# Double-buffered quantised weight tile, squares kept in the silu tiles, and new semaphore counts for the square sum

A Trainium2 kernel in raw Bass, reviewed for correctness before it was run.

## The reference

~~~python
import numpy as np
import jax
import jax.numpy as jnp
def _softmax(x, axis=-1):
    return jax.nn.softmax(x, axis=axis)
def _gelu(x):
    return jax.nn.gelu(x, approximate=True)
def _silu(x):
    return jax.nn.silu(x)
def _sigmoid(x):
    return jax.nn.sigmoid(x)
def _layernorm(x, axis=-1, eps=1e-05):
    m = jnp.mean(x, axis=axis, keepdims=True)
    v = jnp.var(x, axis=axis, keepdims=True)
    return (x - m) / jnp.sqrt(v + eps)
def _scatter_add(tgt, idx, src, axis=0):
    return tgt.at[idx].add(src)
def _segment_sum(src, seg, n):
    return jax.ops.segment_sum(src, seg, n)
kernel_name = 'mk_xattn_ffn_d1_seqx_r4_6b01bd'
def setup_inputs(seed: int=0):
    np.random.seed(seed)
    _w = jnp.asarray
    def _rec_inputs():
        import jax
        import jax.numpy as jnp
        _rk = jax.random.key(seed)
        x = -0.0005207 + 1.001 * jax.random.normal(jax.random.fold_in(_rk, 1), (16, 128, 512), jnp.float32)
        _lenS = 128 - jax.random.randint(jax.random.fold_in(_rk, 7), (16,), 0, max(1, 128 // 4) + 1, jnp.int32)
        _lenS2 = 128 - jax.random.randint(jax.random.fold_in(_rk, 8), (16,), 0, max(1, 128 // 4) + 1, jnp.int32)
        _ctx_2048P = jax.random.normal(jax.random.fold_in(_rk, 11), (16, 16, 512), jnp.float32)
        _ctx_2048c = jax.random.dirichlet(jax.random.fold_in(_rk, 511), 0.3 * jnp.ones((16,), jnp.float32), (16, 128))
        _ctx_2048t = jnp.einsum('bsk,bkd->bsd', _ctx_2048c, _ctx_2048P)
        _ctx_2048t = _ctx_2048t * jax.lax.rsqrt(jnp.mean(jnp.square(_ctx_2048t)) + 1e-12) * 0.953939
        ctx_2048 = -0.000514642 + 1.00011 * (_ctx_2048t + 0.3 * jax.random.normal(jax.random.fold_in(_rk, 611), (16, 128, 512), jnp.float32))
        return (x, ctx_2048)
    x, ctx_2048 = _rec_inputs()
    def _L0_xattn_setup():
        import jax, jax.numpy as jnp
        import numpy as np
        from math import sqrt
        key = jax.random.key(seed)
        kq, kk, kv = jax.random.split(key, 3)
        B, D, N = (8, 128, 512)
        Q = jax.random.normal(kq, (B, D, N), dtype=jnp.float32)
        K = jax.random.normal(kk, (B, D, N), dtype=jnp.float32)
        V = jax.random.normal(kv, (B, D, N), dtype=jnp.float32)
        return {'Q': Q, 'K': K, 'V': V}
    _L0_xattn_all = _L0_xattn_setup()
    _L0_xattn_in = {k: v for k, v in _L0_xattn_all.items() if k in ()}
    del _L0_xattn_all
    def _L0_ffn_setup():
        import jax, jax.numpy as jnp
        import numpy as np
        GROUP_SIZE = 64
        def ternary_quant(w_fp32, g=GROUP_SIZE):
            w = w_fp32.astype(jnp.bfloat16)
            w_g = w.reshape(-1, g)
            scale = jnp.clip(jnp.mean(jnp.abs(w_g), axis=-1, keepdims=True), 1e-08, None)
            q = jnp.clip(jnp.round(w_g / scale), -1, 1)
            w_hat = (q * scale).reshape(w.shape)
            return w + jax.lax.stop_gradient(w_hat - w)
        def rms_norm(x):
            eps = jnp.finfo(x.dtype).eps.astype(jnp.float32)
            xf = x.astype(jnp.float32)
            inv = jax.lax.rsqrt(jnp.mean(xf * xf, axis=-1, keepdims=True) + eps)
            return (xf * inv).astype(x.dtype)
        key = jax.random.key(seed)
        k1, k2, k3 = jax.random.split(key, 3)
        B, S, D = (2, 512, 512)
        H = 4 * D
        x = jax.random.normal(k1, (B, S, D), dtype=jnp.float32).astype(jnp.bfloat16)
        w_gate_up = jax.random.normal(k2, (2 * H, D), dtype=jnp.float32) * 0.02
        w_proj = jax.random.normal(k3, (D, H), dtype=jnp.float32) * 0.02
        return {'x': x, 'w_gate_up': w_gate_up, 'w_proj': w_proj}
    _L0_ffn_all = _L0_ffn_setup()
    _L0_ffn_in = {k: v for k, v in _L0_ffn_all.items() if k in ('w_gate_up', 'w_proj')}
    del _L0_ffn_all
    return {'x': x, 'ctx_2048': ctx_2048, 'L0_ffn_w_gate_up': _L0_ffn_in['w_gate_up'], 'L0_ffn_w_proj': _L0_ffn_in['w_proj']}
def reference(x, ctx_2048, L0_ffn_w_gate_up, L0_ffn_w_proj):
    import jax
    import jax.numpy as jnp
    def _L0_xattn_ref(Q, K, V):
        import jax, jax.numpy as jnp
        import numpy as np
        from math import sqrt
        dk = Q.shape[1]
        x = jnp.einsum('bdn,bdm->bnm', Q, K) / sqrt(dk)
        score = jax.nn.sigmoid(x)
        out = jnp.einsum('bvn,bnm->bvm', V, score)
        return out
    def _L0_ffn_ref(x, w_gate_up, w_proj):
        import jax, jax.numpy as jnp
        import numpy as np
        GROUP_SIZE = 64
        def ternary_quant(w_fp32, g=GROUP_SIZE):
            w = w_fp32.astype(jnp.bfloat16)
            w_g = w.reshape(-1, g)
            scale = jnp.clip(jnp.mean(jnp.abs(w_g), axis=-1, keepdims=True), 1e-08, None)
            q = jnp.clip(jnp.round(w_g / scale), -1, 1)
            w_hat = (q * scale).reshape(w.shape)
            return w + jax.lax.stop_gradient(w_hat - w)
        def rms_norm(x):
            eps = jnp.finfo(x.dtype).eps.astype(jnp.float32)
            xf = x.astype(jnp.float32)
            inv = jax.lax.rsqrt(jnp.mean(xf * xf, axis=-1, keepdims=True) + eps)
            return (xf * inv).astype(x.dtype)
        wq_gu = ternary_quant(w_gate_up)
        gu = jnp.einsum('bsd,hd->bsh', x, wq_gu)
        gate, up = jnp.split(gu, 2, axis=-1)
        h = jax.nn.silu(gate) * up
        hn = rms_norm(h)
        wq_p = ternary_quant(w_proj)
        return jnp.einsum('bsh,dh->bsd', hn, wq_p)
    x = x + _L0_xattn_ref(_layernorm(x, axis=-1), ctx_2048, ctx_2048)
    x = x + _L0_ffn_ref(_layernorm(x, axis=-1), L0_ffn_w_gate_up, L0_ffn_w_proj)
    return x
_drawn_inputs = setup_inputs
def setup_inputs(seed=0):
    import zlib
    import numpy as np
    out = dict(_drawn_inputs(seed))
    spreads = {}
    factors = {}
    for name, (base, spread) in spreads.items():
        noise = np.random.default_rng([zlib.crc32(name.encode()), seed]).standard_normal(out[name].shape)
        drawn = base * np.exp(spread * noise) if base else spread * noise
        out[name] = jnp.asarray(drawn.astype(out[name].dtype))
    for name, factor in factors.items():
        out[name] = (out[name] * factor).astype(out[name].dtype)
    return out
~~~

## The kernel before

This version passed the check below.

~~~python
from contextlib import ExitStack
import concourse.bass as bass
from concourse import mybir
F32 = mybir.dt.float32
F32R = mybir.dt.float32r
F16 = mybir.dt.float16
BF16 = mybir.dt.bfloat16
U32 = mybir.dt.uint32
ALU = mybir.AluOpType
ACT = mybir.ActivationFunctionType
AX = mybir.AxisListType
P = 128
GROUP = 64
X_SCALE = 2048.0
BF16_1E8 = 1.0011717677116394e-08
LN_EPS = 1e-5
RMS_EPS = 2.0 ** -23
def wait(engine, semaphore, value):
    if isinstance(value, int) and value <= 0:
        return
    engine.wait_ge(semaphore, value)
def alone(engine, semaphore, value, made, count):
    engine.wait_ge(made, count)
    wait(engine, semaphore, value)
def row(tensor, i):
    if isinstance(i, int):
        return tensor[:, i, :]
    return tensor[:, bass.ds(i, 1), :].rearrange("p a n -> p (a n)")
def xattn_ffn(nc, x, ctx, w_gate_up, w_proj, out):
    B, S, D = x.shape
    H = w_proj.shape[1]
    KD = D // P
    HC = H // P
    TILES = B
    TPB = 4
    BLOCKS = TILES // TPB
    TOK = TPB * P
    W_COLS = 2 * D
    GPS = W_COLS // GROUP
    GU_STEPS = 2 * H // P // 2
    PER_J = 4
    NJ = HC // PER_J
    LAST = B - 1
    LN2_AT = B - TPB - 2
    assert S == P and D == 512 and H == 4 * D and GU_STEPS == B
    with ExitStack() as stack:
        def sb(name, shape, dt, at=stack):
            return at.enter_context(nc.sbuf_tensor(name, shape, dt))
        def psum(name, shape, dt):
            return stack.enter_context(nc.psum_tensor(name, shape, dt))
        def sem(name):
            return stack.enter_context(nc.semaphore(name))
        X1 = sb("X1", [P, TILES, D], F32)
        WT = sb("WT", [P, 2 * H // P, D], BF16)
        x2T = sb("x2T", [P, 2 * TPB, 2 * D], F16)
        normed = [sb(f"normed{i}", [P, D], F32) for i in range(2)]
        x2_parts = sb("x2_parts", [P, 2, D], F16)
        w_in = [sb(f"w_in{i}", [P, W_COLS], BF16) for i in range(2)]
        w_abs = sb("w_abs", [P, W_COLS], BF16)
        w_q = sb("w_q", [P, W_COLS], BF16)
        scale_b = sb("scale_b", [P, W_COLS], BF16)
        half_b = sb("half_b", [P, W_COLS], BF16)
        w_sum = sb("w_sum", [P, GPS], F32)
        w_scale = sb("w_scale", [P, GPS], BF16)
        ident = sb("ident", [P, P], F32)
        ident16 = sb("ident16", [P, P], F16)
        identb = sb("identb", [P, P], BF16)
        ones = sb("ones", [P, 1], F32)
        neg_half = sb("neg_half", [P, TPB], F32)
        stats = sb("stats", [P, 6], F32)
        mean_var = [sb(f"mean_var{i}", [P, 2], F32) for i in range(2)]
        var_eps = [sb(f"var_eps{i}", [P, 1], F32) for i in range(2)]
        rstd = [sb(f"rstd{i}", [P, 1], F32) for i in range(2)]
        stats2 = sb("stats2", [P, 6], F32)
        mean_var2 = sb("mean_var2", [P, 2], F32)
        var_eps2 = sb("var_eps2", [P, 1], F32)
        rstd2 = sb("rstd2", [P, 1], F32)
        mean_sq = sb("mean_sq", [P, TPB], F32)
        inv_rms = sb("inv_rms", [P, TPB], F32)
        with ExitStack() as phase1:
            C = [sb(f"C{i}", [P, D], F32, phase1) for i in range(2)]
            scores = [sb(f"scores{i}", [P, KD, D], F32, phase1) for i in range(2)]
            VT = [sb(f"VT{i}", [P, D], F32, phase1) for i in range(2)]
            q_hi = [sb(f"q_hi{i}", [P, D], F32R, phase1) for i in range(2)]
            q_lo = [sb(f"q_lo{i}", [P, D], F32R, phase1) for i in range(2)]
            k_hi = [sb(f"k_hi{i}", [P, D], F32R, phase1) for i in range(2)]
            k_lo = [sb(f"k_lo{i}", [P, D], F32R, phase1) for i in range(2)]
            x2_early = sb("x2_early", [P, D], F32, phase1)
        with ExitStack() as phase2:
            h_hi = sb("h_hi", [P, HC, TOK], F32R, phase2)
            h_lo = sb("h_lo", [P, HC, TOK], F32R, phase2)
            WpT = sb("WpT", [P, HC, D], F32R, phase2)
            silu = [sb(f"silu{i}", [P, TOK], F32, phase2) for i in range(2)]
            h = [sb(f"h{i}", [P, TOK], F32, phase2) for i in range(2)]
            h_sq = sb("h_sq", [P, TOK], F32, phase2)
            sq_acc = sb("sq_acc", [P, TOK], F32, phase2)
        pair = [psum(f"pair{i}", [P, 2, D], F32) for i in range(2)]
        acc = [psum(f"acc{i}", [P, D], F32) for i in range(2)]
        w_bank = psum("w_bank", [P, 2 * D], BF16)
        x_bank = psum("x_bank", [P, 2 * D], F16)
        attn_out, vt_bank = acc
        ss_bank = w_bank[:, 0:2 * TPB].bitcast(F32)
        x_in = [sem(f"x_in{i}") for i in range(2)]
        ctx_in = [sem(f"ctx_in{i}") for i in range(2)]
        wt_in = [sem(f"wt_in{i}") for i in range(2)]
        out_done = sem("out_done")
        ident_made, consts_made, idents_cast = sem("ident_made"), sem("consts_made"), sem("idents_cast")
        s_stats, var_ready, rstd_ready, q_ready = sem("s_stats"), sem("var_ready"), sem("rstd_ready"), sem("q_ready")
        kh_ready, qh_ready, kl_ready, ql_ready = sem("kh_ready"), sem("qh_ready"), sem("kl_ready"), sem("ql_ready")
        vt_done, vt_ready = sem("vt_done"), sem("vt_ready")
        qk_done, sig_ready, av_done, res_ready = sem("qk_done"), sem("sig_ready"), sem("av_done"), sem("res_ready")
        wsum_ready, wscale_ready, wabs_ready, wb_ready, w_step, w_quant = (
            sem("wsum_ready"), sem("wscale_ready"), sem("wabs_ready"), sem("wb_ready"), sem("w_step"), sem("w_quant"))
        wt_done, wt_ready = sem("wt_done"), sem("wt_ready")
        s_stats2, var2_ready, rstd2_ready, x2_ready = sem("s_stats2"), sem("var2_ready"), sem("rstd2_ready"), sem("x2_ready")
        x2h_ready, x2l_ready, xt_done, xt_ready = sem("x2h_ready"), sem("x2l_ready"), sem("xt_done"), sem("xt_ready")
        gate_done, up_done, silu_ready, h_ready = sem("gate_done"), sem("up_done"), sem("silu_ready"), sem("h_ready")
        hh_ready, hl_ready, sq_ready, acc_ready = sem("hh_ready"), sem("hl_ready"), sem("sq_ready"), sem("acc_ready")
        ss_done, ms_ready, inv_ready = sem("ss_done"), sem("ms_ready"), sem("inv_ready")
        proj_done, out_ready = sem("proj_done"), sem("out_ready")
        FREE = 2
        def ln2_slot(b):
            return isinstance(b, int) and LN2_AT <= b < LN2_AT + TPB
        def batch(dram, b):
            if isinstance(b, int):
                return dram[b]
            return dram[bass.ds(b, 1)].rearrange("a s d -> (a s) d")
        wg_rows = w_gate_up.rearrange("(n t p) d -> n p t d", t=2, p=P)
        wp_rows = w_proj.rearrange("(j p) (f c) -> f j p c", p=P, c=W_COLS)
        WP_STEPS = wp_rows.shape[0] * wp_rows.shape[1]
        STEPS = GU_STEPS + WP_STEPS
        block = stack.enter_context(nc.Block())
        @block.sync
        def _(sp):
            def load(b, p):
                if not isinstance(b, int) or b >= 2:
                    sp.wait_ge(var_ready, b - 1)
                sp.dma_start(row(X1, b), batch(x, b)).then_inc(x_in[p], 16)
                if not isinstance(b, int) or b >= 2:
                    sp.wait_ge(kl_ready, b - 1)
                    sp.wait_ge(vt_done, b - 1)
                sp.dma_start(C[p][:, :], batch(ctx, b)).then_inc(ctx_in[p], 16)
            load(0, 0)
            load(1, 1)
            with sp.Fori(1, B // 2) as i:
                for p in range(2):
                    load(i * 2 + p, p)
            with sp.Fori(0, TILES) as t:
                sp.wait_ge(out_ready, t + 1)
                sp.dma_start(batch(out, t), row(X1, t)).then_inc(out_done, 16)
            sp.wait_ge(out_done, 16 * TILES)
        @block.gpsimd
        def _(pool):
            def load_w(n, p):
                wait(pool, w_quant, n - 1)
                src = wg_rows[n] if isinstance(n, int) else wg_rows[bass.ds(n, 1)].rearrange("a p t d -> (a p) t d")
                pool.dma_start(w_in[p][:, :].rearrange("p (t d) -> p t d", t=2), src).then_inc(wt_in[p], 16)
            def load_wp(j, f):
                wait(pool, w_quant, j * 2 + (GU_STEPS + f - 1))
                src = wp_rows[f, j] if isinstance(j, int) else wp_rows[f, bass.ds(j, 1)].rearrange("a p c -> (a p) c")
                pool.dma_start(w_in[f][:, :], src).then_inc(wt_in[f], 16)
            def rstd_of(b, p):
                pool.wait_ge(var_ready, b + 1)
                nc.gpsimd.tensor_tensor(rstd[p][:, :], var_eps[p][:, :], neg_half[:, 0:1], ALU.pow).then_inc(rstd_ready, 1)
            def low_parts(b, p):
                wait(pool, qk_done, 2 * (b - 1))
                pool.wait_ge(kh_ready, b + 1)
                nc.gpsimd.tensor_tensor(k_lo[p][:, :], C[p][:, :], k_hi[p][:, :].bitcast(F32),
                                        ALU.subtract).then_inc(kl_ready, 1)
                pool.wait_ge(qh_ready, b + 1)
                nc.gpsimd.tensor_tensor(q_lo[p][:, :], normed[p][:, :], q_hi[p][:, :].bitcast(F32),
                                        ALU.subtract).then_inc(ql_ready, 1)
            def rstd2_of(t):
                pool.wait_ge(var2_ready, t + 1)
                nc.gpsimd.tensor_tensor(rstd2[:, :], var_eps2[:, :], neg_half[:, 0:1], ALU.pow).then_inc(rstd2_ready, 1)
            def x2_low(t, rows):
                pool.wait_ge(x2h_ready, t + 1)
                nc.gpsimd.tensor_tensor(x2_parts[:, 1, :], rows[:, :], x2_parts[:, 0, :],
                                        ALU.subtract).then_inc(x2l_ready, 1)
            load_w(0, 0)
            load_w(1, 1)
            nc.gpsimd.memset(ident[:, :], 0.0).then_inc(ident_made, 1)
            pool.wait_ge(ident_made, 1)
            nc.gpsimd.affine_select(out=ident[:, :], in_=ident[:, :], compare_op=ALU.not_equal, fill=1.0, base=0,
                                    pattern=[[-1, P]], channel_multiplier=1).then_inc(ident_made, 1)
            pool.wait_ge(consts_made, 2)
            rstd_of(0, 0)
            low_parts(0, 0)
            rstd_of(1, 1)
            def slot(b, p):
                if not isinstance(b, int) or b + 1 <= LAST:
                    low_parts(b + 1, 1 - p)
                if not isinstance(b, int) or b + 2 <= LAST:
                    rstd_of(b + 2, p)
                if ln2_slot(b):
                    rstd2_of(b - LN2_AT)
                if not isinstance(b, int) or b + 2 < GU_STEPS:
                    load_w(b + 2, p)
                else:
                    load_wp(0, p)
                if ln2_slot(b):
                    x2_low(b - LN2_AT, x2_early)
            slot(0, 0)
            slot(1, 1)
            with pool.Fori(1, LN2_AT // 2) as i:
                slot(i * 2, 0)
                slot(i * 2 + 1, 1)
            for b in range(LN2_AT, B):
                slot(b, b % 2)
            load_wp(1, 0)
            def ffn_block(b):
                first = isinstance(b, int) and b == 0
                last = isinstance(b, int) and b == BLOCKS - 1
                alone(pool, ss_done, b, consts_made, 2)
                nc.gpsimd.memset(sq_acc[:, :], 0.0).then_inc(acc_ready, 1)
                def chunks(j, odd=False, even=False):
                    for cc in range(PER_J):
                        g = b * HC + j * PER_J + cc
                        if first:
                            pool.wait_ge(hh_ready, g + 1)
                            nc.gpsimd.tensor_tensor(row(h_lo, j * PER_J + cc), h[cc % 2][:, :],
                                                    row(h_hi, j * PER_J + cc).bitcast(F32),
                                                    ALU.subtract).then_inc(hl_ready, 1)
                        pool.wait_ge(sq_ready, g + 1)
                        pool.wait_ge(acc_ready, g + b + 1)
                        nc.gpsimd.tensor_tensor(sq_acc[:, :], sq_acc[:, :], h_sq[:, :], ALU.add).then_inc(acc_ready, 1)
                        if cc == 0 and not last:
                            rstd2_of((b + 1) * TPB + j)
                        if cc == 1 and odd:
                            load_wp(j + 1, 1)
                        if cc == 1 and not last:
                            x2_low((b + 1) * TPB + j, normed[0])
                        if cc == 3 and even:
                            load_wp(j + 2, 0)
                if first:
                    with pool.Fori(0, NJ - 2) as j:
                        chunks(j, True, True)
                    chunks(NJ - 2, True)
                    chunks(NJ - 1)
                else:
                    with pool.Fori(0, NJ) as j:
                        chunks(j)
                pool.wait_ge(ms_ready, b + 1)
                nc.gpsimd.tensor_tensor(inv_rms[:, :], mean_sq[:, :], neg_half[:, :], ALU.pow).then_inc(inv_ready, 1)
            ffn_block(0)
            with pool.Fori(1, BLOCKS - 1) as b:
                ffn_block(b)
            ffn_block(BLOCKS - 1)
        @block.scalar
        def _(act):
            def kq_high(b, p, landed):
                wait(act, qk_done, 2 * (b - 1))
                act.wait_ge(ctx_in[p], landed)
                nc.scalar.activation(k_hi[p][:, :], C[p][:, :], ACT.Copy).then_inc(kh_ready, 1)
                act.wait_ge(q_ready, b + 1)
                nc.scalar.activation(q_hi[p][:, :], normed[p][:, :], ACT.Copy).then_inc(qh_ready, 1)
            def spread_scales(n):
                act.wait_ge(wscale_ready, n + 1)
                wait(act, w_step, n * 4 - 2)
                s = w_scale[:, :].unsqueeze(2).broadcast_to([P, GPS, GROUP])
                nc.scalar.activation(half_b[:, :].rearrange("p (g e) -> p g e", e=GROUP), s, ACT.Copy,
                                     scale=0.5).then_inc(wb_ready, 1)
                nc.scalar.activation(scale_b[:, :].rearrange("p (g e) -> p g e", e=GROUP), s,
                                     ACT.Copy).then_inc(wb_ready, 1)
            def wt_out(n):
                act.wait_ge(wt_done, n + 1)
                dst = WT[:, bass.ds(n * 2, 2), :] if not isinstance(n, int) else WT[:, 2 * n:2 * n + 2, :]
                nc.scalar.activation(dst.rearrange("p a n -> p (a n)"), w_bank[:, :], ACT.Copy).then_inc(wt_ready, 1)
            def x2_high(t, rows):
                act.wait_ge(x2_ready, t + 1)
                wait(act, xt_done, t)
                nc.scalar.activation(x2_parts[:, 0, :], rows[:, :], ACT.Copy).then_inc(x2h_ready, 1)
            def xt_out(t, at):
                act.wait_ge(xt_done, t + 1)
                nc.scalar.activation(row(x2T, at), x_bank[:, :], ACT.Copy).then_inc(xt_ready, 1)
            kq_high(0, 0, 16)
            spread_scales(0)
            def slot(b, p, half):
                if not isinstance(b, int) or b + 1 <= LAST:
                    kq_high(b + 1, 1 - p, 16 * (half + 1 + p))
                act.wait_ge(vt_done, b + 1)
                wait(act, av_done, b - 1)
                nc.scalar.activation(VT[p][:, :], vt_bank[:, :], ACT.Copy).then_inc(vt_ready, 1)
                for i in range(2):
                    act.wait_ge(qk_done, b * 2 + i + 1)
                    nc.scalar.activation(scores[p][:, 2 * i:2 * i + 2, :], pair[i][:, :, :], ACT.Sigmoid,
                                         scale=float(S) ** -0.5).then_inc(sig_ready, 1)
                spread_scales(b + 1)
                if not isinstance(b, int) or b >= 1:
                    wt_out(b - 1)
                if isinstance(b, int) and ln2_slot(b - 1):
                    xt_out(b - 1 - LN2_AT, b - 1 - LN2_AT)
                if ln2_slot(b):
                    x2_high(b - LN2_AT, x2_early)
            slot(0, 0, 0)
            slot(1, 1, 0)
            with act.Fori(1, LN2_AT // 2) as i:
                slot(i * 2, 0, i)
                slot(i * 2 + 1, 1, i)
            for b in range(LN2_AT, B):
                slot(b, b % 2, b // 2)
            wt_out(LAST)
            spread_scales(GU_STEPS + 1)
            def ffn_block(b, at_next):
                first = isinstance(b, int) and b == 0
                last = isinstance(b, int) and b == BLOCKS - 1
                def chunks(j, more=False):
                    for cc in range(PER_J):
                        g = b * HC + j * PER_J + cc
                        p = cc % 2
                        act.wait_ge(gate_done, g + 1)
                        nc.scalar.activation(silu[p][:, :], pair[p][:, 0, :], ACT.Silu,
                                             scale=1.0 / X_SCALE).then_inc(silu_ready, 1)
                        if first and cc in (1, 3):
                            wp_out(j, cc // 2)
                        act.wait_ge(h_ready, g + 1 + FREE)
                        act.wait_ge(acc_ready, g + b + 1)
                        nc.scalar.activation(h_sq[:, :], h[p][:, :], ACT.Square).then_inc(sq_ready, 1)
                        if more and cc in (1, 3):
                            spread_scales(j * 2 + (GU_STEPS + 2 + cc // 2))
                        if cc == 1 and not last:
                            x2_high((b + 1) * TPB + j, normed[0])
                        if cc == 3 and not last:
                            xt_out((b + 1) * TPB + j, at_next * TPB + j)
                if first:
                    with act.Fori(0, NJ - 1) as j:
                        chunks(j, True)
                    chunks(NJ - 1)
                else:
                    with act.Fori(0, NJ) as j:
                        chunks(j)
            def wp_out(j, f):
                act.wait_ge(wt_done, j * 2 + (GU_STEPS + f + 1))
                dst = WpT[:, 8 * f:8 * f + 8, bass.ds(j * P, P)]
                nc.scalar.activation(dst, w_bank[:, :].rearrange("p (c d) -> p c d", d=P), ACT.Copy).then_inc(wt_ready, 1)
            ffn_block(0, 1)
            with act.Fori(1, BLOCKS - 1) as b:
                ffn_block(b, b - 1)
            ffn_block(BLOCKS - 1, 0)
        @block.vector
        def _(dve):
            def ln1_stats(b, p, landed):
                dve.wait_ge(x_in[p], landed)
                nc.vector.bn_stats(stats[:, :], row(X1, b)).then_inc(s_stats, 1)
                dve.wait_ge(s_stats, b * 2 + 1)
            def ln1_variance(b, p):
                nc.vector.bn_aggr(mean_var[p][:, :], stats[:, :]).then_inc(s_stats, 1)
                dve.wait_ge(s_stats, b * 2 + 2)
                nc.vector.tensor_scalar(var_eps[p][:, :], mean_var[p][:, 1:2], LN_EPS, None,
                                        ALU.add).then_inc(var_ready, 1)
            def ln1_apply(b, p):
                dve.wait_ge(rstd_ready, b + 1)
                wait(dve, ql_ready, b - 1)
                nc.vector.tensor_scalar(normed[p][:, :], row(X1, b), mean_var[p][:, 0:1], rstd[p][:, :],
                                        ALU.subtract, ALU.mult).then_inc(q_ready, 1)
            def residual(b):
                dve.wait_ge(av_done, b + 1)
                nc.vector.tensor_tensor(row(X1, b), row(X1, b), attn_out[:, :], ALU.add).then_inc(res_ready, 1)
            def group_scales(n, p, landed):
                dve.wait_ge(wt_in[p], landed)
                nc.vector.tensor_reduce(w_sum[:, :], w_in[p][:, :].rearrange("p (g e) -> p g e", e=GROUP), AX.X, ALU.add,
                                        apply_absolute_value=True).then_inc(wsum_ready, 1)
            def round_scales(n):
                dve.wait_ge(wsum_ready, n + 1)
                wait(dve, wb_ready, n * 2)
                nc.vector.tensor_scalar(w_scale[:, :], w_sum[:, :], 1.0 / GROUP, BF16_1E8, ALU.mult,
                                        ALU.max).then_inc(wscale_ready, 1)
            def magnitudes(n, p):
                wait(dve, w_quant, n)
                nc.vector.tensor_scalar(w_abs[:, :].bitcast(U32), w_in[p][:, :].bitcast(U32), 0x7FFF7FFF, None,
                                        ALU.bitwise_and).then_inc(wabs_ready, 1)
            def q_mask(n):
                wait(dve, wt_done, n)
                dve.wait_ge(wb_ready, n * 2 + 1)
                dve.wait_ge(wabs_ready, n + 1)
                nc.vector.tensor_tensor(w_q[:, :], w_abs[:, :], half_b[:, :], ALU.is_gt).then_inc(w_step, 1)
            def q_hat(n):
                dve.wait_ge(wb_ready, n * 2 + 2)
                dve.wait_ge(w_step, n * 4 + 1)
                nc.vector.tensor_tensor(w_q[:, :], w_q[:, :], scale_b[:, :], ALU.mult).then_inc(w_step, 1)
            def q_minus(n):
                dve.wait_ge(w_step, n * 4 + 2)
                nc.vector.tensor_tensor(w_q[:, :], w_q[:, :], w_abs[:, :], ALU.subtract).then_inc(w_step, 1)
            def q_plus(n):
                dve.wait_ge(w_step, n * 4 + 3)
                nc.vector.tensor_tensor(w_q[:, :], w_q[:, :], w_abs[:, :], ALU.add).then_inc(w_step, 1)
            def q_sign(n, p):
                dve.wait_ge(w_step, n * 4 + 4)
                nc.vector.scalar_tensor_tensor(w_q[:, :].bitcast(U32), w_in[p][:, :].bitcast(U32), 0x80008000,
                                               w_q[:, :].bitcast(U32), ALU.bitwise_and,
                                               ALU.bitwise_or).then_inc(w_quant, 1)
            def ln2_stats(t):
                wait(dve, rstd2_ready, t)
                nc.vector.bn_stats(stats2[:, :], row(X1, t)).then_inc(s_stats2, 1)
                dve.wait_ge(s_stats2, t * 2 + 1)
            def ln2_variance(t):
                nc.vector.bn_aggr(mean_var2[:, :], stats2[:, :]).then_inc(s_stats2, 1)
                dve.wait_ge(s_stats2, t * 2 + 2)
                nc.vector.tensor_scalar(var_eps2[:, :], mean_var2[:, 1:2], X_SCALE ** -2, LN_EPS * X_SCALE ** -2,
                                        ALU.mult, ALU.add).then_inc(var2_ready, 1)
            def ln2_apply(t, rows):
                dve.wait_ge(rstd2_ready, t + 1)
                wait(dve, x2l_ready, t)
                nc.vector.tensor_scalar(rows[:, :], row(X1, t), mean_var2[:, 0:1], rstd2[:, :],
                                        ALU.subtract, ALU.mult).then_inc(x2_ready, 1)
            nc.vector.memset(ones[:, :], 1.0).then_inc(consts_made, 1)
            nc.vector.memset(neg_half[:, :], -0.5).then_inc(consts_made, 1)
            ln1_stats(0, 0, 16)
            ln1_variance(0, 0)
            dve.wait_ge(ident_made, 2)
            nc.vector.tensor_copy(ident16[:, :], ident[:, :]).then_inc(idents_cast, 1)
            nc.vector.tensor_copy(identb[:, :], ident[:, :]).then_inc(idents_cast, 1)
            ln1_apply(0, 0)
            ln1_stats(1, 1, 16)
            ln1_variance(1, 1)
            group_scales(0, 0, 16)
            round_scales(0)
            magnitudes(0, 0)
            def slot(b, p, half):
                if not isinstance(b, int) or b + 1 <= LAST:
                    ln1_apply(b + 1, 1 - p)
                if not isinstance(b, int) or b >= 2:
                    residual(b - 2)
                q_mask(b)
                ahead = not isinstance(b, int) or b + 2 <= LAST
                if ahead:
                    ln1_stats(b + 2, p, 16 * (half + 2))
                q_hat(b)
                if ahead:
                    ln1_variance(b + 2, p)
                if ln2_slot(b):
                    ln2_stats(b - LN2_AT)
                q_minus(b)
                if ln2_slot(b):
                    ln2_variance(b - LN2_AT)
                q_plus(b)
                group_scales(b + 1, 1 - p, 16 * (half + 1 + p))
                q_sign(b, p)
                round_scales(b + 1)
                magnitudes(b + 1, 1 - p)
                if ln2_slot(b):
                    ln2_apply(b - LN2_AT, x2_early)
            slot(0, 0, 0)
            slot(1, 1, 0)
            with dve.Fori(1, LN2_AT // 2) as i:
                slot(i * 2, 0, i)
                slot(i * 2 + 1, 1, i)
            for b in range(LN2_AT, B):
                slot(b, b % 2, b // 2)
            residual(LAST - 1)
            n = GU_STEPS
            q_mask(n)
            q_hat(n)
            q_minus(n)
            q_plus(n)
            group_scales(n + 1, 1, 16 * ((n + 1) // 2 + 1))
            q_sign(n, 0)
            round_scales(n + 1)
            magnitudes(n + 1, 1)
            residual(LAST)
            dve.wait_ge(sig_ready, 2 * B)
            dve.sem_inc(h_ready, FREE)
            dve.sem_inc(hl_ready, FREE)
            def ffn_block(b):
                first = isinstance(b, int) and b == 0
                last = isinstance(b, int) and b == BLOCKS - 1
                def chunks(j, odd=False, even=False):
                    for cc in range(PER_J):
                        c = j * PER_J + cc
                        g = b * HC + j * PER_J + cc
                        p = cc % 2
                        n = j * 2 + (GU_STEPS + 1 + cc // 2)
                        step = (odd, odd, even, even)[cc]
                        more = step and (cc < 2 and even or cc >= 2)
                        f = 1 - cc // 2
                        if cc == 0 and not last:
                            ln2_stats((b + 1) * TPB + j)
                        dve.wait_ge(silu_ready, g + 1)
                        dve.wait_ge(up_done, g + 1)
                        dve.wait_ge(hl_ready, g + 1)
                        nc.vector.tensor_tensor(h[p][:, :], silu[p][:, :], pair[p][:, 1, :], ALU.mult).then_inc(h_ready, 1)
                        if step and p == 0:
                            q_mask(n)
                        if step and p == 1:
                            q_sign(n, f)
                        if cc == 0 and not last:
                            ln2_variance((b + 1) * TPB + j)
                        dve.wait_ge(h_ready, g + 1 + FREE)
                        nc.vector.tensor_copy(row(h_hi, c), h[p][:, :]).then_inc(hh_ready, 1)
                        if cc == 1 and not last:
                            ln2_apply((b + 1) * TPB + j, normed[0])
                        if not first:
                            dve.wait_ge(hh_ready, g + 1)
                            nc.vector.tensor_tensor(row(h_lo, c), h[p][:, :], row(h_hi, c).bitcast(F32),
                                                    ALU.subtract).then_inc(hl_ready, 1)
                        if step and p == 0:
                            q_hat(n)
                            q_minus(n)
                            q_plus(n)
                        if step and p == 1 and more:
                            group_scales(n + 1, 1 - f, j * 16 + 16 * ((GU_STEPS + 2 + cc // 2) // 2 + 1))
                            magnitudes(n + 1, 1 - f)
                            round_scales(n + 1)
                if first:
                    with dve.Fori(0, NJ - 1) as j:
                        chunks(j, True, True)
                    chunks(NJ - 1, True)
                else:
                    with dve.Fori(0, NJ) as j:
                        chunks(j)
                dve.wait_ge(ss_done, b + 1)
                nc.vector.tensor_scalar(mean_sq[:, :], ss_bank, 1.0 / H, RMS_EPS * X_SCALE ** 2,
                                        ALU.mult, ALU.add).then_inc(ms_ready, 1)
                dve.wait_ge(inv_ready, b + 1)
                for u in range(TPB):
                    t = b * TPB + u
                    dve.wait_ge(proj_done, t + 1)
                    nc.vector.scalar_tensor_tensor(row(X1, t), acc[u % 2][:, :], inv_rms[:, u:u + 1], row(X1, t),
                                                   ALU.mult, ALU.add).then_inc(out_ready, 1)
            ffn_block(0)
            with dve.Fori(1, BLOCKS - 1) as b:
                ffn_block(b)
            ffn_block(BLOCKS - 1)
        @block.tensor
        def _(pe):
            def transpose_ctx(b, p, landed):
                pe.wait_ge(ctx_in[p], landed)
                wait(pe, vt_ready, b)
                for n in range(KD):
                    last = nc.tensor.transpose(vt_bank[:, n * P:(n + 1) * P], C[p][:, n * P:(n + 1) * P], ident[:, :])
                last.then_inc(vt_done, 1)
            def qk(b, p):
                pe.wait_ge(kl_ready, b + 1)
                pe.wait_ge(ql_ready, b + 1)
                for i in range(2):
                    wait(pe, sig_ready, b * 2 + i - 1)
                    for r in range(2):
                        n = slice((2 * i + r) * P, (2 * i + r + 1) * P)
                        for a, (left, right) in enumerate(((q_hi, k_hi), (q_hi, k_lo), (q_lo, k_hi))):
                            last = nc.tensor.matmul(pair[i][:, r, :], left[p][:, n], right[p][:, :],
                                                    start=(a == 0), stop=(a == 2))
                    last.then_inc(qk_done, 1)
            def transpose_w(n):
                pe.wait_ge(w_quant, n + 1)
                wait(pe, wt_ready, n)
                for k in range(W_COLS // P):
                    last = nc.tensor.transpose(w_bank[:, k * P:(k + 1) * P], w_q[:, k * P:(k + 1) * P], identb[:, :])
                last.then_inc(wt_done, 1)
            def attend(b, p):
                pe.wait_ge(sig_ready, b * 2 + 2)
                pe.wait_ge(vt_ready, b + 1)
                wait(pe, res_ready, b)
                for n in range(KD):
                    last = nc.tensor.matmul(attn_out[:, :], VT[p][:, n * P:(n + 1) * P], scores[p][:, n, :],
                                            start=(n == 0), stop=(n == KD - 1))
                last.then_inc(av_done, 1)
            def transpose_x2(t):
                pe.wait_ge(x2l_ready, t + 1)
                wait(pe, xt_ready, t)
                for part in range(2):
                    for k in range(KD):
                        at = (part * KD + k) * P
                        last = nc.tensor.transpose(x_bank[:, at:at + P], x2_parts[:, part, k * P:(k + 1) * P],
                                                   ident16[:, :])
                last.then_inc(xt_done, 1)
            def slot(b, p, half):
                transpose_ctx(b, p, 16 * (half + 1))
                qk(b, p)
                if not isinstance(b, int) or b >= 1:
                    transpose_w(b - 1)
                    attend(b - 1, 1 - p)
                    if ln2_slot(b):
                        transpose_x2(b - LN2_AT)
            pe.wait_ge(ident_made, 2)
            pe.wait_ge(idents_cast, 2)
            slot(0, 0, 0)
            slot(1, 1, 0)
            with pe.Fori(1, LN2_AT // 2) as i:
                slot(i * 2, 0, i)
                slot(i * 2 + 1, 1, i)
            for b in range(LN2_AT, B):
                slot(b, b % 2, b // 2)
            transpose_w(LAST)
            attend(LAST, 1)
            def ffn_block(b, at):
                first = isinstance(b, int) and b == 0
                last_block = isinstance(b, int) and b == BLOCKS - 1
                with pe.Fori(0, NJ) as j:
                    pe.wait_ge(xt_ready, b * TPB + TPB)
                    for cc in range(PER_J):
                        g = b * HC + j * PER_J + cc
                        p = cc % 2
                        pe.wait_ge(h_ready, g + (FREE - 1))
                        for side, done in ((0, gate_done), (1, up_done)):
                            w = row(WT, j * PER_J + (side * HC + cc))
                            for k in range(KD):
                                for part in range(2):
                                    n = (part * KD + k) * P
                                    rows = (x2T[:, at * TPB:(at + 1) * TPB, n:n + P] if isinstance(at, int)
                                            else x2T[:, bass.ds(at * TPB, TPB), n:n + P])
                                    last = nc.tensor.matmul(pair[p][:, side, :], w[:, k * P:(k + 1) * P], rows,
                                                            start=(k == 0 and part == 0),
                                                            stop=(k == KD - 1 and part == 1))
                            last.then_inc(done, 1)
                        if first and cc in (0, 2):
                            transpose_w(j * 2 + (GU_STEPS + cc // 2))
                        if cc == 2 and not last_block:
                            transpose_x2((b + 1) * TPB + j)
                if first:
                    pe.wait_ge(wt_ready, STEPS)
                for u in range(TPB):
                    wait(pe, out_ready, b * TPB + (u - 1))
                    for c in range(HC):
                        if u == 0:
                            pe.wait_ge(hl_ready, b * HC + (c + 1 + FREE))
                        for part, rows in enumerate((h_hi, h_lo)):
                            last = nc.tensor.matmul(acc[u % 2][:, :], rows[:, c, u * P:(u + 1) * P], WpT[:, c, :],
                                                    start=(c == 0 and part == 0), stop=(c == HC - 1 and part == 1))
                    last.then_inc(proj_done, 1)
                    if u == 0:
                        pe.wait_ge(acc_ready, b * (HC + 1) + (HC + 1))
                        wait(pe, ms_ready, b)
                        for v in range(TPB):
                            ss = nc.tensor.matmul(ss_bank[:, v:v + 1], sq_acc[:, v * P:(v + 1) * P], ones[:, :],
                                                  start=True, stop=True)
                        ss.then_inc(ss_done, 1)
            pe.wait_ge(wt_ready, GU_STEPS)
            ffn_block(0, 0)
            with pe.Fori(1, BLOCKS - 1) as b:
                ffn_block(b, b * -1 + 2)
            ffn_block(BLOCKS - 1, 1)
def kernel(x, ctx_2048, L0_ffn_w_gate_up, L0_ffn_w_proj):
    import numpy as np
    import concourse.bacc as bacc
    from concourse.bass_utils import run_bass_kernel_spmd
    nc = bacc.Bacc("TRN2", target_bir_lowering=False, num_devices=1)
    arrays, args = {}, []
    for name, a in (("x", x), ("ctx", ctx_2048), ("w_gate_up", L0_ffn_w_gate_up), ("w_proj", L0_ffn_w_proj)):
        arrays[name] = np.ascontiguousarray(a)
        args.append(nc.dram_tensor(name, arrays[name].shape, mybir.dt.from_np(arrays[name].dtype),
                                   kind="ExternalInput").ap())
    args.append(nc.dram_tensor("out", arrays["x"].shape, F32, kind="ExternalOutput").ap())
    xattn_ffn(nc, *args)
    return run_bass_kernel_spmd(nc, [arrays], core_ids=[0]).results[0]["out"]
~~~

## The change

The quantised weight tile `w_q` becomes a pair, so VectorE can quantise the next weight step while TensorE is still transposing the previous one. SBUF use stays level because `h_sq` is dropped: ScalarE writes each square back into the silu tile that the product has just consumed, and GpSimd adds it from there. The zeroing of `sq_acc` now counts `ZEROED` = 2 on `acc_ready`, so the wait that frees a silu tile is positive from the first chunk on. In the attention slots, ScalarE also drains the weight transposes before it spreads the next scales.

~~~diff
--- before.py
+++ after.py
@@ -56,9 +56,9 @@
         normed = [sb(f"normed{i}", [P, D], F32) for i in range(2)]
         x2_parts = sb("x2_parts", [P, 2, D], F16)
         w_in = [sb(f"w_in{i}", [P, W_COLS], BF16) for i in range(2)]
         w_abs = sb("w_abs", [P, W_COLS], BF16)
-        w_q = sb("w_q", [P, W_COLS], BF16)
+        w_q = [sb(f"w_q{i}", [P, W_COLS], BF16) for i in range(2)]
         scale_b = sb("scale_b", [P, W_COLS], BF16)
         half_b = sb("half_b", [P, W_COLS], BF16)
         w_sum = sb("w_sum", [P, GPS], F32)
         w_scale = sb("w_scale", [P, GPS], BF16)
@@ -91,9 +91,8 @@
             h_lo = sb("h_lo", [P, HC, TOK], F32R, phase2)
             WpT = sb("WpT", [P, HC, D], F32R, phase2)
             silu = [sb(f"silu{i}", [P, TOK], F32, phase2) for i in range(2)]
             h = [sb(f"h{i}", [P, TOK], F32, phase2) for i in range(2)]
-            h_sq = sb("h_sq", [P, TOK], F32, phase2)
             sq_acc = sb("sq_acc", [P, TOK], F32, phase2)
         pair = [psum(f"pair{i}", [P, 2, D], F32) for i in range(2)]
         acc = [psum(f"acc{i}", [P, D], F32) for i in range(2)]
         w_bank = psum("w_bank", [P, 2 * D], BF16)
@@ -117,8 +116,9 @@
         gate_done, up_done, silu_ready, h_ready = sem("gate_done"), sem("up_done"), sem("silu_ready"), sem("h_ready")
         hh_ready, hl_ready, sq_ready, acc_ready = sem("hh_ready"), sem("hl_ready"), sem("sq_ready"), sem("acc_ready")
         ss_done, ms_ready, inv_ready = sem("ss_done"), sem("ms_ready"), sem("inv_ready")
         proj_done, out_ready = sem("proj_done"), sem("out_ready")
+        ZEROED = 2
         FREE = 2
         def ln2_slot(b):
             return isinstance(b, int) and LN2_AT <= b < LN2_AT + TPB
         def batch(dram, b):
@@ -211,9 +211,9 @@
             def ffn_block(b):
                 first = isinstance(b, int) and b == 0
                 last = isinstance(b, int) and b == BLOCKS - 1
                 alone(pool, ss_done, b, consts_made, 2)
-                nc.gpsimd.memset(sq_acc[:, :], 0.0).then_inc(acc_ready, 1)
+                nc.gpsimd.memset(sq_acc[:, :], 0.0).then_inc(acc_ready, ZEROED)
                 def chunks(j, odd=False, even=False):
                     for cc in range(PER_J):
                         g = b * HC + j * PER_J + cc
                         if first:
@@ -221,10 +221,10 @@
                             nc.gpsimd.tensor_tensor(row(h_lo, j * PER_J + cc), h[cc % 2][:, :],
                                                     row(h_hi, j * PER_J + cc).bitcast(F32),
                                                     ALU.subtract).then_inc(hl_ready, 1)
                         pool.wait_ge(sq_ready, g + 1)
-                        pool.wait_ge(acc_ready, g + b + 1)
-                        nc.gpsimd.tensor_tensor(sq_acc[:, :], sq_acc[:, :], h_sq[:, :], ALU.add).then_inc(acc_ready, 1)
+                        pool.wait_ge(acc_ready, g + (b + 1) * ZEROED)
+                        nc.gpsimd.tensor_tensor(sq_acc[:, :], sq_acc[:, :], silu[cc % 2][:, :], ALU.add).then_inc(acc_ready, 1)
                         if cc == 0 and not last:
                             rstd2_of((b + 1) * TPB + j)
                         if cc == 1 and odd:
                             load_wp(j + 1, 1)
@@ -284,11 +284,11 @@
                 for i in range(2):
                     act.wait_ge(qk_done, b * 2 + i + 1)
                     nc.scalar.activation(scores[p][:, 2 * i:2 * i + 2, :], pair[i][:, :, :], ACT.Sigmoid,
                                          scale=float(S) ** -0.5).then_inc(sig_ready, 1)
-                spread_scales(b + 1)
                 if not isinstance(b, int) or b >= 1:
                     wt_out(b - 1)
+                spread_scales(b + 1)
                 if isinstance(b, int) and ln2_slot(b - 1):
                     xt_out(b - 1 - LN2_AT, b - 1 - LN2_AT)
                 if ln2_slot(b):
                     x2_high(b - LN2_AT, x2_early)
@@ -308,15 +308,15 @@
                     for cc in range(PER_J):
                         g = b * HC + j * PER_J + cc
                         p = cc % 2
                         act.wait_ge(gate_done, g + 1)
+                        act.wait_ge(acc_ready, g + (b * ZEROED + 1))
                         nc.scalar.activation(silu[p][:, :], pair[p][:, 0, :], ACT.Silu,
                                              scale=1.0 / X_SCALE).then_inc(silu_ready, 1)
                         if first and cc in (1, 3):
                             wp_out(j, cc // 2)
                         act.wait_ge(h_ready, g + 1 + FREE)
-                        act.wait_ge(acc_ready, g + b + 1)
-                        nc.scalar.activation(h_sq[:, :], h[p][:, :], ACT.Square).then_inc(sq_ready, 1)
+                        nc.scalar.activation(silu[p][:, :], h[p][:, :], ACT.Square).then_inc(sq_ready, 1)
                         if more and cc in (1, 3):
                             spread_scales(j * 2 + (GU_STEPS + 2 + cc // 2))
                         if cc == 1 and not last:
                             x2_high((b + 1) * TPB + j, normed[0])
@@ -368,27 +368,27 @@
             def magnitudes(n, p):
                 wait(dve, w_quant, n)
                 nc.vector.tensor_scalar(w_abs[:, :].bitcast(U32), w_in[p][:, :].bitcast(U32), 0x7FFF7FFF, None,
                                         ALU.bitwise_and).then_inc(wabs_ready, 1)
-            def q_mask(n):
-                wait(dve, wt_done, n)
+            def q_mask(n, p):
+                wait(dve, wt_done, n - 1)
                 dve.wait_ge(wb_ready, n * 2 + 1)
                 dve.wait_ge(wabs_ready, n + 1)
-                nc.vector.tensor_tensor(w_q[:, :], w_abs[:, :], half_b[:, :], ALU.is_gt).then_inc(w_step, 1)
-            def q_hat(n):
+                nc.vector.tensor_tensor(w_q[p][:, :], w_abs[:, :], half_b[:, :], ALU.is_gt).then_inc(w_step, 1)
+            def q_hat(n, p):
                 dve.wait_ge(wb_ready, n * 2 + 2)
                 dve.wait_ge(w_step, n * 4 + 1)
-                nc.vector.tensor_tensor(w_q[:, :], w_q[:, :], scale_b[:, :], ALU.mult).then_inc(w_step, 1)
-            def q_minus(n):
+                nc.vector.tensor_tensor(w_q[p][:, :], w_q[p][:, :], scale_b[:, :], ALU.mult).then_inc(w_step, 1)
+            def q_minus(n, p):
                 dve.wait_ge(w_step, n * 4 + 2)
-                nc.vector.tensor_tensor(w_q[:, :], w_q[:, :], w_abs[:, :], ALU.subtract).then_inc(w_step, 1)
-            def q_plus(n):
+                nc.vector.tensor_tensor(w_q[p][:, :], w_q[p][:, :], w_abs[:, :], ALU.subtract).then_inc(w_step, 1)
+            def q_plus(n, p):
                 dve.wait_ge(w_step, n * 4 + 3)
-                nc.vector.tensor_tensor(w_q[:, :], w_q[:, :], w_abs[:, :], ALU.add).then_inc(w_step, 1)
+                nc.vector.tensor_tensor(w_q[p][:, :], w_q[p][:, :], w_abs[:, :], ALU.add).then_inc(w_step, 1)
             def q_sign(n, p):
                 dve.wait_ge(w_step, n * 4 + 4)
-                nc.vector.scalar_tensor_tensor(w_q[:, :].bitcast(U32), w_in[p][:, :].bitcast(U32), 0x80008000,
-                                               w_q[:, :].bitcast(U32), ALU.bitwise_and,
+                nc.vector.scalar_tensor_tensor(w_q[p][:, :].bitcast(U32), w_in[p][:, :].bitcast(U32), 0x80008000,
+                                               w_q[p][:, :].bitcast(U32), ALU.bitwise_and,
                                                ALU.bitwise_or).then_inc(w_quant, 1)
             def ln2_stats(t):
                 wait(dve, rstd2_ready, t)
                 nc.vector.bn_stats(stats2[:, :], row(X1, t)).then_inc(s_stats2, 1)
@@ -420,21 +420,21 @@
                 if not isinstance(b, int) or b + 1 <= LAST:
                     ln1_apply(b + 1, 1 - p)
                 if not isinstance(b, int) or b >= 2:
                     residual(b - 2)
-                q_mask(b)
+                q_mask(b, p)
                 ahead = not isinstance(b, int) or b + 2 <= LAST
                 if ahead:
                     ln1_stats(b + 2, p, 16 * (half + 2))
-                q_hat(b)
+                q_hat(b, p)
                 if ahead:
                     ln1_variance(b + 2, p)
                 if ln2_slot(b):
                     ln2_stats(b - LN2_AT)
-                q_minus(b)
+                q_minus(b, p)
                 if ln2_slot(b):
                     ln2_variance(b - LN2_AT)
-                q_plus(b)
+                q_plus(b, p)
                 group_scales(b + 1, 1 - p, 16 * (half + 1 + p))
                 q_sign(b, p)
                 round_scales(b + 1)
                 magnitudes(b + 1, 1 - p)
@@ -448,12 +448,12 @@
             for b in range(LN2_AT, B):
                 slot(b, b % 2, b // 2)
             residual(LAST - 1)
             n = GU_STEPS
-            q_mask(n)
-            q_hat(n)
-            q_minus(n)
-            q_plus(n)
+            q_mask(n, 0)
+            q_hat(n, 0)
+            q_minus(n, 0)
+            q_plus(n, 0)
             group_scales(n + 1, 1, 16 * ((n + 1) // 2 + 1))
             q_sign(n, 0)
             round_scales(n + 1)
             magnitudes(n + 1, 1)
@@ -479,9 +479,9 @@
                         dve.wait_ge(up_done, g + 1)
                         dve.wait_ge(hl_ready, g + 1)
                         nc.vector.tensor_tensor(h[p][:, :], silu[p][:, :], pair[p][:, 1, :], ALU.mult).then_inc(h_ready, 1)
                         if step and p == 0:
-                            q_mask(n)
+                            q_mask(n, f)
                         if step and p == 1:
                             q_sign(n, f)
                         if cc == 0 and not last:
                             ln2_variance((b + 1) * TPB + j)
@@ -493,11 +493,11 @@
                             dve.wait_ge(hh_ready, g + 1)
                             nc.vector.tensor_tensor(row(h_lo, c), h[p][:, :], row(h_hi, c).bitcast(F32),
                                                     ALU.subtract).then_inc(hl_ready, 1)
                         if step and p == 0:
-                            q_hat(n)
-                            q_minus(n)
-                            q_plus(n)
+                            q_hat(n, f)
+                            q_minus(n, f)
+                            q_plus(n, f)
                         if step and p == 1 and more:
                             group_scales(n + 1, 1 - f, j * 16 + 16 * ((GU_STEPS + 2 + cc // 2) // 2 + 1))
                             magnitudes(n + 1, 1 - f)
                             round_scales(n + 1)
@@ -539,13 +539,13 @@
                         for a, (left, right) in enumerate(((q_hi, k_hi), (q_hi, k_lo), (q_lo, k_hi))):
                             last = nc.tensor.matmul(pair[i][:, r, :], left[p][:, n], right[p][:, :],
                                                     start=(a == 0), stop=(a == 2))
                     last.then_inc(qk_done, 1)
-            def transpose_w(n):
+            def transpose_w(n, p):
                 pe.wait_ge(w_quant, n + 1)
                 wait(pe, wt_ready, n)
                 for k in range(W_COLS // P):
-                    last = nc.tensor.transpose(w_bank[:, k * P:(k + 1) * P], w_q[:, k * P:(k + 1) * P], identb[:, :])
+                    last = nc.tensor.transpose(w_bank[:, k * P:(k + 1) * P], w_q[p][:, k * P:(k + 1) * P], identb[:, :])
                 last.then_inc(wt_done, 1)
             def attend(b, p):
                 pe.wait_ge(sig_ready, b * 2 + 2)
                 pe.wait_ge(vt_ready, b + 1)
@@ -566,9 +566,9 @@
             def slot(b, p, half):
                 transpose_ctx(b, p, 16 * (half + 1))
                 qk(b, p)
                 if not isinstance(b, int) or b >= 1:
-                    transpose_w(b - 1)
+                    transpose_w(b - 1, 1 - p)
                     attend(b - 1, 1 - p)
                     if ln2_slot(b):
                         transpose_x2(b - LN2_AT)
             pe.wait_ge(ident_made, 2)
@@ -579,9 +579,9 @@
                 slot(i * 2, 0, i)
                 slot(i * 2 + 1, 1, i)
             for b in range(LN2_AT, B):
                 slot(b, b % 2, b // 2)
-            transpose_w(LAST)
+            transpose_w(LAST, 1)
             attend(LAST, 1)
             def ffn_block(b, at):
                 first = isinstance(b, int) and b == 0
                 last_block = isinstance(b, int) and b == BLOCKS - 1
@@ -602,9 +602,9 @@
                                                             start=(k == 0 and part == 0),
                                                             stop=(k == KD - 1 and part == 1))
                             last.then_inc(done, 1)
                         if first and cc in (0, 2):
-                            transpose_w(j * 2 + (GU_STEPS + cc // 2))
+                            transpose_w(j * 2 + (GU_STEPS + cc // 2), cc // 2)
                         if cc == 2 and not last_block:
                             transpose_x2((b + 1) * TPB + j)
                 if first:
                     pe.wait_ge(wt_ready, STEPS)
@@ -617,9 +617,9 @@
                             last = nc.tensor.matmul(acc[u % 2][:, :], rows[:, c, u * P:(u + 1) * P], WpT[:, c, :],
                                                     start=(c == 0 and part == 0), stop=(c == HC - 1 and part == 1))
                     last.then_inc(proj_done, 1)
                     if u == 0:
-                        pe.wait_ge(acc_ready, b * (HC + 1) + (HC + 1))
+                        pe.wait_ge(acc_ready, (b + 1) * (HC + ZEROED))
                         wait(pe, ms_ready, b)
                         for v in range(TPB):
                             ss = nc.tensor.matmul(ss_bank[:, v:v + 1], sq_acc[:, v * P:(v + 1) * P], ones[:, :],
                                                   start=True, stop=True)
~~~

## The check

The check is the build for the chip, then a run in the instruction-level simulator with its race detector on. The run must end, and the outputs must be finite and agree with the reference within bounds. The ways it can end:

A. it passes
B. a data race: two accesses to the same memory (SBUF, PSUM or DRAM) that nothing orders, a PSUM bank conflict among them
C. a semaphore race: a wait that different increments can meet, or an increment or clear that is not ordered with a wait and can change what the wait sees
D. deadlock or hang: instructions wait on each other for ever, whether the build finds the cycle, the simulator stops, or the run times out
E. NaN or inf turns up in an output or on the way
F. wrong values: finite, but they differ from the reference by more than the check allows
G. a read of memory that was never written or still holds another tile's data, or an access out of bounds
H. the build refuses the kernel: no space, an operand or instruction that the hardware rules do not allow, or a check of the builder such as low-precision accumulation
I. the chip stops the program with an error

## The review, before the run

**`w_q` pair.** `q_mask(n, p)` now waits `wt_done >= n - 1`. Transposing step m raises `wt_done` to m+1, so n-1 means step n-2, the last user of `w_q[p]`, has been read. For n = 0 and 1 the helper skips the wait, and both tiles are fresh.
- Slots use p = b % 2 and PE uses `transpose_w(b - 1, 1 - p)`.
- The tail uses step 16 with 0. In the FFN, DVE handles n = 2j+17 with f = 1 and n = 2j+18 with f = 0.
- PE transposes 2j+16 with 0 and 2j+17 with 1. Writer and reader agree for steps 0 to 23.

**What the stricter wait also ordered.** `wt_done >= n` carried transitive orderings, so each was rechecked.
- `w_abs` is guarded by `w_quant`, `half_b`/`scale_b` by `w_step >= 4n-2`, `w_scale` by `wb_ready`, and `w_sum` through `wb_ready`.
- `mean_var[p]`: `rstd_ready >= b+2` follows GpSimd's `low_parts(b)`, which waited for `qh_ready`, hence for `ln1_apply(b)`.
- `mean_var2` in slots 10 to 13 loses its cross-engine chain. The old path ran through `transpose_x2(t-1)`, which precedes `transpose_w(b-1)` on PE. What remains is DVE's own order: `ln2_stats(t)` waits on its own `s_stats2` before `bn_aggr` overwrites what `ln2_apply(t-1)` read.
- The earlier version already relies on in-order DVE completion. The last output of a block reads `inv_rms`, and GpSimd rewrites it in the next block on the strength of a later DVE `ms_ready`. It also relies on in-order ACT completion for `wb_ready >= 2n+1`. This suspicion is closed.

**`silu` reuse.** ACT writes silu, DVE reads it into `h`, ACT waits `h_ready >= g+1+FREE` and squares into the same tile. GpSimd waits `sq_ready >= g+1` and adds it. The next overwrite is chunk g+2.

**`acc_ready` counts.** With g = 16b+l, block b starts at 18b, the memset gives 18b+2, and add l gives 18b+l+3.
- The GpSimd wait `g + (b + 1) * ZEROED` = 18b+l+2 means all earlier adds are done.
- The ACT wait `g + (b * ZEROED + 1)` = 18b+l+1 is exactly add l-2. For l = 0 and 1 it is the memset, which follows every add of the previous block.
- The PE wait `(b + 1) * (HC + ZEROED)` = 18(b+1) is the last add.
- Only GpSimd increments this semaphore, and each add waits for the one before.

**`h` reuse.** Square g-2 reads `h[p]` and DVE rewrites it at chunk g after `silu_ready >= g+1`. Silu g waited for add g-2, which waited for square g-2.

**Deadlock.** Silu g needs add g-2, which depends on squares, `hh_ready` and DVE work of earlier chunks only. At a block start, ACT needs the memset. That needs `ss_done`, which needs only the previous block. In block 0 the memset follows `load_wp(1, 0)`, which needs `q_sign(16)` from the DVE tail before the FFN.

The ScalarE reorder is also safe. `wt_out(b-1)` needs PE slot b after `qk(b)` and DVE slot b-1, and neither needs `spread_scales(b+1)`.

**Space.** `w_q` gains 2 KiB and `h_sq` gives back 2 KiB, so the peak is unchanged at about 207.5 KiB. The Trainium skill's SBUF page gives about 208 KiB as usable. Phase 1 spans 42 KiB and lies under `h_hi` and part of `h_lo`. `silu`, `h` and `sq_acc` stay above it, so the early memset touches no live attention buffer.

**Numerics and shapes.** The same fp32 squares are added in the same order. `silu` and `h_sq` have the same shape and dtype. No bare `w_q` or `h_sq` reference remains.

**Least trusted place.** `then_inc(acc_ready, ZEROED)` puts an increment of 2 on an engine instruction. The Trainium skill's overview lists 1 for compute semaphores, and the earlier code used 2 only through `dve.sem_inc`, as in `dve.sem_inc(h_ready, FREE)`. A wait value inside the jump is not new, since PE already waits `h_ready >= 1` across that increment. The `mean_var2` order comes second.

A 0.87, B 0.04, C 0.02, D 0.02, E 0.005, F 0.01, G 0.005, H 0.025, I 0.005

Forecast: A

## The result

The version passed the check.

## Why

The change holds because every relaxed or renumbered wait still names the last user of the memory it guards.

**`w_q` pair.** PE reads a tile in `transpose_w` and raises `wt_done` to m+1 after step m. DVE's `wait(dve, wt_done, n - 1)` therefore covers step n-2, the previous reader of `w_q[p]`. A wait for n-2 would name step n-3, which used the other tile; the read of step n-2 would then be ordered through `wb_ready`, because ScalarE now drains step n-2 before it spreads the scales of step n.

The tile choice also agrees. In the FFN, DVE writes step 2j+17 with f = 1 and step 2j+18 with f = 0. PE reads 2j+16 and 2j+17 with `cc // 2`, which is 0 and 1. A swapped parity would transpose the wrong weights.

**`silu` reuse.** A tile now has four uses, in this order:
- ACT writes Silu.
- DVE multiplies and raises `h_ready`.
- ACT waits `h_ready, g + 1 + FREE` and writes the square.
- GpSimd waits `sq_ready, g + 1` and adds it.

The next Silu into that tile waits `act.wait_ge(acc_ready, g + (b * ZEROED + 1))`.

**`acc_ready` numbers.** With g = 16b + l, block b starts at 18b, the memset makes it 18b+2, and add l makes it 18b+l+3.
- GpSimd waits for 18b+l+2: every earlier add.
- ACT waits for 18b+l+1: add l-2, the last reader of that tile. For l = 0 and l = 1 it takes the memset to meet the wait, and from block 1 on the memset follows `ss_done`, hence all adds of the block before.
- PE waits for 18(b+1): add 15.

Three slips would have broken this.
- A memset still counting 1 leaves the first add waiting for 2 at a count of 1, a deadlock.
- PE's old constant of 17 in block 0 is met after add 14, so the sum would race with the last add.
- An ACT wait one lower lets Silu overwrite a square that GpSimd is still reading.

**`h` tiles.** Square g-2 reads `h[p]` before DVE rewrites it. DVE waits `silu_ready, g + 1`. Silu g itself waited for add g-2, which waited for that square.

**Orderings the old `wt_done` wait also carried.** `w_abs`, `half_b`, `scale_b` and `w_scale` have their own waits: `w_quant`, `w_step` at 4n-2 and `wb_ready`. `mean_var2` does lose its path through PE. Its writer and its reader are both DVE instructions, so DVE's own order remains, with the wait on `s_stats2` between `ln2_apply(t-1)` and `bn_aggr`.

**ScalarE order.** `wt_out(b - 1)` needs `transpose_w(b-1)`, which needs `q_sign(b-1)` from DVE's slot b-1 and `wt_out(b-2)`. Neither depends on `spread_scales(b + 1)`, so moving it forward closes no cycle.

**Space.** The second `w_q` is 1024 bf16, 2 KiB per partition. The removed `h_sq` was 512 fp32, also 2 KiB.

The evidence is one passing run of the whole version. No run isolates a part, so the slips above are reasoned (not run). The pass does not show that any wait is as loose as it could be, nor that the change saves time (not run).

## On a chip

The pass leaves open whether an increment of 2 on a completing GpSimd memset behaves on a chip as it did here: the Trainium skill's page "Trainium Kernel Development and Optimization" says compute semaphores increment by 1. It also leaves open places that rest on one engine finishing its instructions in order, such as the rewrite of `mean_var2`; that rests on the code, and no chip run is shown.

## The review in hindsight

The forecast was right. Two steps decided it. One was writing `acc_ready` as 18b+2 after the memset and 18b+l+3 after add l, then checking the three waits against those values one by one. The other was asking what the stronger `wt_done` wait had ordered besides `w_q`, which found the lost path for `mean_var2` and closed it with DVE's own order and a comparable dependence already present in the earlier version.

The review put its least trust in `then_inc(acc_ready, ZEROED)`. The build and the simulator accepted it, so it was not a fault under this check, and the small chance it was given was fair. The SBUF total and the four uses of the silu tiles also stand when recounted. No real flaw is found in the argument.

## What to carry to other kernels

When a buffer is doubled and its wait relaxed by one step, check that the new count names the last user of the same half, and list every other buffer the old wait also ordered. When an increment changes size, recompute each wait on that semaphore on all engines, at the first and last trip of a block. When a scratch buffer is folded into another, write down the full sequence of writers and readers of the shared tile and find one wait for each handover.
